# A change to a kernel

A Trainium2 kernel in raw Bass. Each change is traced through the code before it is run; then its result is given, and at the end why.

## The inputs

From the reference program:

~~~python
kernel_name = 'mk_gnn_resnorm_d2_gnn_r8_790b30'
~~~

The reference program's inputs, by name, type and shape:

~~~text
x: float32 [1250, 1024]
src: int32 [20000]
dst: int32 [20000]
L0_gnn_W_self0: float32 [1024, 1024]
L0_gnn_W_neigh0: float32 [1024, 1024]
L0_gnn_b0: float32 [1024]
L0_gnn_W_self1: float32 [1024, 1024]
L0_gnn_W_neigh1: float32 [1024, 1024]
L0_gnn_b1: float32 [1024]
L1_gnn_W: float32 [1024, 1024]
L1_gnn_b: float32 [1024]
~~~

## The kernel

This version passes the check below. Parts that the changes do not touch are left out, as marked.

~~~python
from contextlib import ExitStack
import concourse.bass as bass
from concourse import mybir
P = 128
PSUM_COLS = 512
WINDOW = 48
NO_NODE = 4095
SKIP = 1 << 22
KEY_SHIFT = 2048
EPS = 1e-5
F32 = mybir.dt.float32
F32R = mybir.dt.float32r
I32 = mybir.dt.int32
ACT = mybir.ActivationFunctionType
ALU = mybir.AluOpType
AX_X = mybir.AxisListType.X
def build(nc, x, src, dst, w_self0, w_neigh0, b0, w_self1, w_neigh1, b1, w_gcn, b_gcn, out):
    N, D = x.shape
    E = src.shape[0]
    NT = -(-N // P)
    LAST = N - (NT - 1) * P
    KD = D // P
    NC = D // PSUM_COLS
    EP = 125
    EC = E // EP
    BATCH = EC // NT
    SLOTS = 2
    PAIRS = NT // SLOTS
    BLOCK = NT * P
    CELLS = NT * P * BLOCK
    HALO = EC + 2 * WINDOW
    PAIR_KEYS = BLOCK // EC
    ZEROS = 2 * P
    KEY_LOAD = 1000
    assert E == EP * EC and EC % NT == 0 and NT % SLOTS == 0 and KD % SLOTS == 0
    assert E % KEY_LOAD == 0 and KEY_LOAD % PAIR_KEYS == 0 and KEY_LOAD <= D
    assert BATCH * WINDOW <= BLOCK and N < KEY_SHIFT - 1 and SKIP > CELLS
# ... lines 38 to 43 stand in the diff
            return ctx.enter_context(nc.sbuf_tensor(name, shape, dt))
        def sem(name):
            return ctx.enter_context(nc.semaphore(name))
        def dram(name, shape, dt=F32):
            return nc.dram_tensor(name, shape, dt, kind="Internal").ap()
# ... lines 49 to 54 stand in the diff
        u_hi = sb("u_hi", [P, NT, D], F32R)
        u_lo = sb("u_lo", [P, NT, D], F32R)
        w_hi = sb("w_hi", [P, KD, D], F32R)
        w_lo = sb("w_lo", [P, KD, D], F32R)
        xt_hi = sb("xt_hi", [P, SLOTS, D], F32R)
        xt_lo = sb("xt_lo", [P, SLOTS, D], F32R)
        adj = sb("adj", [P, SLOTS, BLOCK], F32R)
        ones = sb("ones", [P, 2], F32R)
        xin = sb("xin", [P, SLOTS, D], F32)
        raw = sb("raw", [P, SLOTS, D], F32)
        outb = sb("outb", [P, SLOTS, D], F32)
        bias = sb("bias", [P, D], F32)
        zeros = sb("zeros", [P, ZEROS], F32)
        ident = sb("ident", [P, P], F32)
        key = sb("key", [P, HALO], F32)
# ... lines 70 to 75 stand in the diff
        mult_slot = sb("mult_slot", [P, SLOTS, BATCH], F32)
        bad = sb("bad", [P, 4], F32)
        flag = sb("flag", [P, 2], I32)
        dinv = sb("dinv", [P, NT], F32)
        degc = sb("degc", [P, SLOTS], F32)
        dsum = sb("dsum", [P, NT], F32)
        dpart = sb("dpart", [P, SLOTS, NT], F32)
        dsqrt = sb("dsqrt", [P, NT], F32)
        dscale = sb("dscale", [P, NT], F32)
# ... lines 85 to 100 stand in the diff
        edges_in = sem("edges_in")
        halo_set = sem("halo_set")
        ident_zero = sem("ident_zero")
        ident_ready = sem("ident_ready")
        ones_ready = sem("ones_ready")
# ... lines 106 to 111 stand in the diff
        flag_ready = sem("flag_ready")
        keys_out = sem("keys_out")
        keys_in = sem("keys_in")
        keys_used = sem("keys_used")
        pair_eq = sem("pair_eq")
        pair_sum = sem("pair_sum")
        same = sem("same")
        batch_ready = sem("batch_ready")
        batch_copied = sem("batch_copied")
# ... lines 121 to 127 stand in the diff
        xt_turned = sem("xt_turned")
        xt_hi_done = sem("xt_hi_done")
        xt_lo_done = sem("xt_lo_done")
        w_hi_done = sem("w_hi_done")
        w_lo_done = sem("w_lo_done")
        w_used = sem("w_used")
        acc_full = sem("acc_full")
        acc_free = sem("acc_free")
        u_hi_done = sem("u_hi_done")
        u_lo_done = sem("u_lo_done")
        res_done = sem("res_done")
        deg_step = sem("deg_step")
        dsum_zero = sem("dsum_zero")
# ... lines 141 to 159 stand in the diff
        def rows(t):
            return LAST if isinstance(t, int) and t == NT - 1 else P
        def tiles(eng, body):
            with eng.Fori(0, PAIRS - 1) as i:
                for s in range(SLOTS):
# ... lines 165 to 170 stand in the diff
            return buf[:, :, bass.ds(c * P, P)]
        block = ctx.enter_context(nc.Block())
# ... lines 173 to 195 stand in the diff
                    sp.wait_ge(dsum_part, NT)
# ... lines 197 to 261 stand in the diff
                            sp.wait_ge(scattered[s], 16 * EC // SLOTS)
# ... lines 263 to 269 stand in the diff
            for s in range(SLOTS):
                sp.wait_ge(stored[s], 16 * ((STORE[GCN_AGG] + 1) * PAIRS + 1))
        @block.gpsimd
        def _(pool):
            nc.gpsimd.memset(e_dst[0:EP, :], NO_NODE).then_inc(halo_set, 1)
            nc.gpsimd.memset(e_src[0:EP, :], NO_NODE).then_inc(halo_set, 1)
# ... lines 276 to 280 left out
            pool.wait_ge(zeros_ready, 1)
            def clear(table, done):
# ... lines 283 to 289 stand in the diff
                    if scattered_before or not isinstance(i, int):
# ... lines 291 to 297 stand in the diff
                    for j in range(BATCH):
                        pool.indirect_dma_start(
                            table, bass.IndirectOffsetOnAxis(ap=idx_slot[0:EP, s, j:j + 1], axis=0),
                            mult_slot[0:EP, s, j:j + 1], None, bounds_check=CELLS - 1, oob_is_err=False,
                        ).then_inc(scattered[s], 16)
                for s in range(SLOTS):
                    batch(0, s)
# ... lines 305 to 310 stand in the diff
                pool.dma_start(keys_scr.rearrange("(p c) -> p c", c=EC), key[0:EP, WINDOW:WINDOW + EC]).then_inc(keys_out, 16)
                pool.wait_ge(keys_out, 16)
                spread = keys_scr.rearrange("(n k) -> n k", k=KEY_LOAD)
                with pool.Fori(0, E // KEY_LOAD) as n:
# ... lines 315 to 328 stand in the diff
                    act.wait_ge(wt_turned, c + 1)
# ... lines 330 to 344 stand in the diff
                elif q == SELF1:
                    act.wait_ge(res_done, t + 1)
                elif q == MEAN0:
                    act.wait_ge(relu_done, t + 1)
                else:
                    act.wait_ge(norm_done, (0 if q == MEAN1 else NT) + t + 1)
                n = rows(t) if q == GCN_AGG else P
                act.dma_start(results[q][bass.ds(t * P, n), :], outb[0:n, s, :]).then_inc(stored[s], 16)
            def evict(q, t, s):
                if q in (NEIGH0, NEIGH1):
                    act.wait_ge(acc_full, q * NT + t + 1)
                    nc.scalar.activation(row(u_hi, t), acc[:, s, :], ACT.Copy).then_inc(u_hi_done, 1)
                elif q == GCN_LIN:
                    act.wait_ge(acc_free, SLOTS + q * NT + t + 1)
                    nc.scalar.activation(row(u_hi, t), outb[:, s, :], ACT.Copy, scale=dscale[:, bass.ds(t, 1)]
                                         ).then_inc(u_hi_done, 1)
                else:
                    if q in (MEAN1, GCN_AGG):
                        act.wait_ge(mv_done, (0 if q == MEAN1 else NT) + t + 1)
                        nc.scalar.activation(std[:, s:s + 1], mv[:, s, 1:2], ACT.Sqrt, bias=eps[:, 0:1]).then_inc(std_done, 1)
                    store(q, t, s)
# ... lines 366 to 382 stand in the diff
                if q == MEAN0:
                    act.wait_ge(dsum_done, NT)
                    nc.scalar.activation(dsqrt[:, :], dsum[:, :], ACT.Sqrt, bias=1.0).then_inc(dsqrt_done, 1)
        @block.vector
        def _(dve):
            def turn_lo(l, t, s):
                dve.wait_ge(xt_hi_done, l * NT + t + 1)
                nc.vector.tensor_tensor(xt_lo[:, s, :], turned[:, :], xt_hi[:, s, :].bitcast(F32), ALU.subtract
                                        ).then_inc(xt_lo_done, 1)
            def split_lo(l, c, s):
                dve.wait_ge(w_hi_done, l * KD + c + 1)
                if l == LIN[GCN_LIN]:
# ... lines 395 to 401 stand in the diff
                def then_next(ins):
                    steps[0] += 1
                    ins.then_inc(prep, 1)
# ... lines 405 to 418 stand in the diff
                for index, r_hi, r_lo, s_hi, s_lo in ((idx_in, dst_hi, dst_lo, src_hi, src_lo),
                                                      (idx_out, src_hi, src_lo, dst_hi, dst_lo)):
                    at = index[0:EP, :]
                    then_next(nc.vector.scalar_tensor_tensor(at, s_hi, float(P), r_lo, ALU.mult, ALU.add))
                    then_next(nc.vector.scalar_tensor_tensor(at, s_lo, float(BLOCK), at, ALU.mult, ALU.add))
                    then_next(nc.vector.scalar_tensor_tensor(at, r_hi, float(P * BLOCK), at, ALU.mult, ALU.add))
                dve.wait_ge(bad_summed, 1)
# ... lines 426 to 431 stand in the diff
                            c = n * (KEY_LOAD // PAIR_KEYS) + m
                            eq = adj[0:EP, 1, :].rearrange("p (e k) -> p e k", k=PAIR_KEYS)
                            mine = key[0:EP, own].unsqueeze(2).broadcast_to([EP, EC, PAIR_KEYS])
                            all_of = bias[0:EP, bass.ds(m * PAIR_KEYS, PAIR_KEYS)].unsqueeze(1).broadcast_to([EP, EC, PAIR_KEYS])
# ... lines 436 to 448 stand in the diff
                own = key[0:EP, bass.ds(b * BATCH + WINDOW, BATCH)].unsqueeze(2).broadcast_to([EP, BATCH, WINDOW])
                for k, (first, found) in enumerate(((0, before), (WINDOW + 1, behind))):
                    near = windows(key[0:EP, bass.ds(b * BATCH + first, BATCH)])
                    nc.vector.tensor_tensor(eq, own, near, ALU.is_equal).then_inc(same, 1)
                    dve.wait_ge(same, b * STEPS + 2 * k + 1)
                    nc.vector.tensor_reduce(found, eq.bitcast(F32), AX_X, ALU.add).then_inc(same, 1)
                    dve.wait_ge(same, b * STEPS + 2 * k + 2)
                nc.vector.scalar_tensor_tensor(times, before, 1.0, behind, ALU.add, ALU.add).then_inc(same, 1)
                nc.vector.tensor_scalar(skip, before, 0.0, float(SKIP), ALU.is_gt, ALU.mult).then_inc(same, 1)
                dve.wait_ge(same, b * STEPS + 6)
# ... lines 459 to 464 stand in the diff
                return bass.AP(tensor=ap.tensor, offset=ap.offset, ap=[*ap.ap, [1, WINDOW]])
            def degrees(t, s):
                nc.vector.tensor_scalar(degc[:, s:s + 1], count[:, s, 0:1], 1.0, None, ALU.max).then_inc(deg_step, 1)
                dve.wait_ge(deg_step, 2 * t + 1)
                nc.vector.reciprocal(dinv[:, bass.ds(t, 1)], degc[:, s:s + 1]).then_inc(deg_step, 1)
# ... lines 470 to 472 left out
                nc.vector.tensor_tensor(dsum[:, :], dsum[:, :], dpart[:, s, :], ALU.add).then_inc(dsum_done, 1)
                dve.wait_ge(dsum_done, t + 1)
                dve.wait_ge(deg_step, 2 * t + 2)
            def norm(q, t, s):
                n = (0 if q == MEAN1 else NT) + t + 1
                for c in range(NC):
                    nc.vector.bn_stats(stats[:, s, c, :], outb[:, s, c * PSUM_COLS:(c + 1) * PSUM_COLS]).then_inc(stats_done, 1)
# ... lines 480 to 490 stand in the diff
                    dve.wait_ge(u_hi_done, (0 if q == NEIGH0 else NT) + t + 1)
                    nc.vector.tensor_tensor(row(u_lo, t), acc[:, s, :], row(u_hi, t).bitcast(F32), ALU.subtract).then_inc(acc_free, 1)
                    return
                dve.wait_ge(acc_full, q * NT + t + 1)
                if q in STORE:
                    dve.wait_ge(stored[s], 16 * (STORE[q] * PAIRS + pair + 1))
                elif q == GCN_LIN:
                    dve.wait_ge(stored[s], 16 * ((STORE[MEAN1] + 1) * PAIRS + 1))
                if q in biases:
                    dve.wait_ge(bias_full, 16 * (list(biases).index(q) + 1))
# ... lines 501 to 555 stand in the diff
                    if q in AGG and q + 1 in LIN and chunk is not None:
# ... lines 557 to 574 stand in the diff
                ins.then_inc(wt_turned, 1)
# ... lines 576 to 589 stand in the diff
                    for a, right in ((left[0], w_hi), (left[0], w_lo), (left[1], w_hi)):
                        for n in range(NC):
                            cols = slice(n * PSUM_COLS, (n + 1) * PSUM_COLS)
                            ins = nc.tensor.matmul(acc[:, s, cols], a, right[:, k, cols], start=(k == 0 and right is w_hi and a is left[0]),
                                                   stop=(k == KD - 1 and a is left[1]))
                    if k == KD - 1:
                        ins.then_inc(acc_full, 1)
                    elif s == SLOTS - 1:
                        ins.then_inc(w_used, 1)
            def aggregate(q, t, pair, s, chunk, exact):
                def typed(ap):
# ... lines 601 to 611 stand in the diff
                        nc.tensor.matmul(count[:, s, 0:2], a, typed(ones[0:n_k, :]), start=(k == 0), stop=(k == NT - 1))
                    for part in (u_hi, u_lo):
                        for n in range(NC):
                            cols = slice(n * PSUM_COLS, (n + 1) * PSUM_COLS)
                            ins = nc.tensor.matmul(acc[:, s, cols], a, typed(part[0:n_k, k, cols]),
                                                   start=(k == 0 and part is u_hi), stop=(k == NT - 1 and part is u_lo))
                ins.then_inc(acc_full, 1)
# ... lines 619 to 621 left out
            pe.wait_ge(ones_ready, 2)
            turn_tile(NEIGH0, 0, 0, 0)
            pe.wait_ge(bad_ready, 1)
            nc.tensor.matmul(count[0:1, 0, 0:1], bad[0:EP, 0:1], ones_f[0:EP, :], start=True, stop=True).then_inc(bad_summed, 1)
            for q in range(8):
                if q in LIN:
                    tiles(pe, lambda t, pair, s, chunk, q=q: linear(q, t, pair, s))
                    continue
# ... lines 630 to 637 stand in the diff
                    tiles(pe, lambda t, pair, s, chunk, q=q: aggregate(q, t, pair, s, chunk, False))
# ... lines 639 to 656 left out
~~~

## The check

Each version is built for the chip and then run in the instruction-level simulator with its race detector on. The run must end, and the outputs must be finite and agree with the reference within bounds. A version can fail by a data race, a semaphore race, a deadlock, NaN or inf, wrong values, a read of memory that it has not written, or a refusal by the build. The simulator fills memory that was never written with NaN and refuses most reads of bytes that still belong to an earlier tile. The race detector takes semaphore waits and drains, with what follows from them, as order. Queue order serves between TensorE's matmuls and transposes, except in the row-tile case below; on another engine it does not order a compute instruction's write after an earlier compute instruction's read, whatever the distance. It also counts as data races, when nothing orders them, two engines on one PSUM bank and 32-partition quadrant, reads included; two matmuls from different row tiles of one tiling mode into one bank and quadrant; and two Pool instructions in which different Q7 cores both read or both write the same 16 partitions, the cores being counted from each operand's start partition. A wait on an engine's compute instruction covers its earlier compute instructions. Most reads of SBUF or PSUM bytes last written under another tensor's name are refused, padding included.

## Change 1, to the kernel above

~~~diff
--- before.py
+++ after.py
@@ -38,6 +38,8 @@
     NEIGH0, SELF0, MEAN0, NEIGH1, SELF1, MEAN1, GCN_LIN, GCN_AGG = range(8)
     LIN = {NEIGH0: 0, SELF0: 1, NEIGH1: 2, SELF1: 3, GCN_LIN: 4}
     AGG = {MEAN0: 0, MEAN1: 1, GCN_AGG: 2}
+    TURN = {NEIGH0: 0, NEIGH1: 1, GCN_LIN: 2}
+    XIN = {NEIGH0: 0, MEAN0: 1, NEIGH1: 2, SELF1: 3, MEAN1: 4, GCN_LIN: 5, GCN_AGG: 6}
     STORE = {SELF0: 0, MEAN0: 1, SELF1: 2, MEAN1: 3, GCN_AGG: 4}
     with ExitStack() as ctx:
         def sb(name, shape, dt):
@@ -49,6 +51,8 @@
         self_scr = dram("self_scr", [NT * P, D])
         h_scr = dram("h_scr", [NT * P, D])
         y_scr = dram("y_scr", [NT * P, D])
+        xt_hi_scr = dram("xt_hi_scr", [NT * P, D])
+        xt_lo_scr = dram("xt_lo_scr", [NT * P, D])
         keys_scr = dram("keys_scr", [E])
         adj_in = dram("adj_in", [CELLS, 1])
         adj_out = dram("adj_out", [CELLS, 1])
@@ -70,6 +74,8 @@
         idx_in = sb("idx_in", [P, EC], I32)
         idx_out = sb("idx_out", [P, EC], I32)
         mult = sb("mult", [P, EC], F32)
+        loops = sb("loops", [P, EC], F32)
+        ones_nt = sb("ones_nt", [P, NT], F32)
         pairs = sb("pairs", [P, EC], F32)
         repeat = sb("repeat", [P, 4, BATCH], F32)
         idx_slot = sb("idx_slot", [P, SLOTS, BATCH], I32)
@@ -85,16 +91,18 @@
         stats = sb("stats", [P, SLOTS, NC, 6], F32)
         mv = sb("mv", [P, SLOTS, 2], F32)
         std = sb("std", [P, SLOTS], F32)
+        var = sb("var", [P, SLOTS], F32)
         rstd = sb("rstd", [P, SLOTS], F32)
         eps = sb("eps", [P, 1], F32)
         scrap_dve = sb("scrap_dve", [P, 1], F32)
         scrap_pool = sb("scrap_pool", [P, 1], F32)
         ones_f = sb("ones_f", [P, 1], F32)
-        e_dst = outb[:, 0, 0:HALO].bitcast(I32)
-        e_src = outb[:, 0, HALO:2 * HALO].bitcast(I32)
-        part = [outb[:, 1, i * EC:(i + 1) * EC].bitcast(I32) for i in range(4)]
-        sums = [outb[:, 0, 2 * HALO + i * EC:2 * HALO + (i + 1) * EC] for i in range(2)]
-        assert 2 * HALO + 2 * EC <= D and 4 * EC <= D
+        e_dst = bias[:, 0:HALO].bitcast(I32)
+        e_src = bias[:, HALO:2 * HALO].bitcast(I32)
+        e_part = [*(bias[:, 2 * HALO + i * EC:2 * HALO + (i + 1) * EC].bitcast(I32) for i in range(3)), mult[:, :].bitcast(I32)]
+        falls, long = (idx[:, :].bitcast(F32) for idx in (idx_in, idx_out))
+        assert 2 * HALO + 3 * EC <= D
+        raw_slots = [raw[:, 0, :], raw[:, 1, :], outb[:, 0, :], outb[:, 1, :]]
         acc = ctx.enter_context(nc.psum_tensor("acc", [P, SLOTS, D], F32))
         turned = ctx.enter_context(nc.psum_tensor("turned", [P, D], F32))
         count = ctx.enter_context(nc.psum_tensor("count", [P, SLOTS, PSUM_COLS], F32))
@@ -106,6 +114,7 @@
         zeros_ready = sem("zeros_ready")
         cleared_in = sem("cleared_in")
         cleared_out = sem("cleared_out")
+        diagonal_set = sem("diagonal_set")
         prep = sem("prep")
         bad_ready = sem("bad_ready")
         bad_summed = sem("bad_summed")
@@ -121,7 +130,9 @@
         scattered = [sem(f"scattered{s}") for s in range(SLOTS)]
         wt_turned = sem("wt_turned")
         xin_full = [sem(f"xin_full{s}") for s in range(SLOTS)]
-        raw_full = [sem(f"raw_full{s}") for s in range(SLOTS)]
+        raw_full = [sem(f"raw_full{s}") for s in range(2 * SLOTS)]
+        xt_stored = [sem(f"xt_stored{s}") for s in range(SLOTS)]
+        xt_full = [sem(f"xt_full{s}") for s in range(SLOTS)]
         adj_full = [sem(f"adj_full{s}") for s in range(SLOTS)]
         stored = [sem(f"stored{s}") for s in range(SLOTS)]
         bias_full = sem("bias_full")
@@ -141,19 +152,16 @@
         dsum_part = sem("dsum_part")
         dsum_done = sem("dsum_done")
         dsqrt_done = sem("dsqrt_done")
-        dscale_done = sem("dscale_done")
+        dscale_step = sem("dscale_step")
         relu_done = sem("relu_done")
-        loop_added = sem("loop_added")
-        z_done = sem("z_done")
         stats_done = sem("stats_done")
         mv_done = sem("mv_done")
         std_done = sem("std_done")
-        rstd_done = sem("rstd_done")
+        rstd_step = sem("rstd_step")
         norm_done = sem("norm_done")
         eps_ready = sem("eps_ready")
-        sources = {NEIGH0: x, SELF0: x, MEAN0: self_scr, NEIGH1: h_scr, SELF1: h_scr, MEAN1: self_scr,
-                   GCN_LIN: y_scr, GCN_AGG: y_scr}
-        made_by = {MEAN0: SELF0, NEIGH1: MEAN0, SELF1: MEAN0, MEAN1: SELF1, GCN_LIN: MEAN1, GCN_AGG: MEAN1}
+        sources = {NEIGH0: x, MEAN0: self_scr, NEIGH1: h_scr, SELF1: x, MEAN1: self_scr, GCN_LIN: y_scr, GCN_AGG: y_scr}
+        made_by = {MEAN0: SELF0, NEIGH1: MEAN0, MEAN1: SELF1, GCN_LIN: MEAN1, GCN_AGG: MEAN1}
         results = {SELF0: self_scr, MEAN0: h_scr, SELF1: self_scr, MEAN1: y_scr, GCN_AGG: out}
         weights = [w_neigh0, w_self0, w_neigh1, w_self1, w_gcn]
         biases = {SELF0: b0, SELF1: b1, GCN_LIN: b_gcn}
@@ -165,6 +173,15 @@
                     body(i * SLOTS + s, i, s, i * SLOTS + s)
             for s in range(SLOTS):
                 body(NT - SLOTS + s, PAIRS - 1, s, None)
+        def raw_slot(l, c):
+            return c % (2 * SLOTS) if l in (LIN[NEIGH0], LIN[SELF0], LIN[SELF1]) else c % SLOTS
+        def raw_count(l, c):
+            before = sum(raw_slot(m, d) == raw_slot(l, c) for m in range(l) for d in range(KD))
+            return before + sum(raw_slot(l, d) == raw_slot(l, c) for d in range(c + 1))
+        def raw_wait(l, c, s):
+            if isinstance(c, int):
+                return 16 * raw_count(l, c)
+            return 16 * raw_count(l, s) + 8 * (c - s)
         def row(buf, t):
             return buf[:, bass.ds(t, 1), :].rearrange("p a d -> p (a d)")
         def turned_part(buf, c):
@@ -173,23 +190,41 @@
         @block.sync
         def _(sp):
             def load_weights(l, c, s):
-                if l == LIN[GCN_LIN] and isinstance(c, int) and c < SLOTS:
-                    sp.wait_ge(res_done, NT - SLOTS + s + 1)
-                elif l > 0 or c >= SLOTS:
+                if not isinstance(c, int):
                     sp.wait_ge(w_lo_done, l * KD + c - SLOTS + 1)
-                sp.dma_start(raw[:, s, :], weights[l][bass.ds(c * P, P), :]).then_inc(raw_full[s], 16)
+                elif raw_slot(l, c) >= SLOTS and c < 2 * SLOTS:
+                    if l == LIN[SELF0]:
+                        sp.wait_ge(w_lo_done, LIN[SELF0] * KD)
+                    elif l == LIN[SELF1]:
+                        sp.wait_ge(stored[s % SLOTS], 16 * ((STORE[MEAN0] + 1) * PAIRS + 1))
+                elif raw_count(l, c) > 1:
+                    chunks = [m * KD + d for m in range(l + 1) for d in range(KD)
+                              if m * KD + d < l * KD + c and raw_slot(m, d) == raw_slot(l, c)]
+                    sp.wait_ge(w_lo_done, chunks[-1] + 1)
+                slot = s if not isinstance(c, int) else raw_slot(l, c)
+                sp.dma_start(raw_slots[slot], weights[l][bass.ds(c * P, P), :]).then_inc(raw_full[slot], 16)
             def load_tile(q, t, pair, s):
-                before, t_before = (q, t - SLOTS) if not isinstance(t, int) or t >= SLOTS else (q - 1, NT - SLOTS + s)
-                if before == GCN_AGG:
-                    sp.wait_ge(z_done, t_before + 1)
-                elif before in LIN:
-                    sp.wait_ge(xt_turned, LIN[before] * NT + t_before + 1)
+                before, t_before = q, t - SLOTS
+                if isinstance(t, int) and t < SLOTS:
+                    before = next((p for p in XIN if XIN[p] == XIN[q] - 1), None)
+                    t_before = NT - SLOTS + s
+                if before in TURN:
+                    sp.wait_ge(xt_turned, TURN[before] * NT + t_before + 1)
+                elif before == SELF1:
+                    sp.wait_ge(res_done, t_before + 1)
                 elif before in AGG:
                     sp.wait_ge(acc_free, SLOTS + before * NT + t_before + 1)
                 if q in made_by:
                     sp.wait_ge(stored[s], 16 * (STORE[made_by[q]] * PAIRS + pair + 2))
                 n = rows(t) if sources[q] is x else P
                 sp.dma_start(xin[0:n, s, :], sources[q][bass.ds(t * P, n), :]).then_inc(xin_full[s], 16)
+            def load_turned(q, t, s):
+                sp.wait_ge(acc_full, q * NT + t - SLOTS + 1)
+                if isinstance(t, int) and t < SLOTS:
+                    for b in range(SLOTS):
+                        sp.wait_ge(xt_stored[b], 16 + 32 * (TURN[q - 1] + 1) * PAIRS)
+                for scr, buf in ((xt_hi_scr, xt_hi), (xt_lo_scr, xt_lo)):
+                    sp.dma_start(buf[:, s, :].bitcast(F32), scr[bass.ds(t * P, P), :]).then_inc(xt_full[s], 16)
             def load_adj(q, t, s):
                 if isinstance(t, int) and t < SLOTS and q != MEAN0:
                     sp.wait_ge(acc_full, ({MEAN1: MEAN0, GCN_AGG: MEAN1}[q] + 1) * NT)
@@ -197,65 +232,48 @@
                 table = (adj_out if q == GCN_AGG else adj_in).rearrange("(a p b) o -> a p (b o)", p=P, b=BLOCK)
                 sp.dma_start(adj[:, s, :].bitcast(F32), table[bass.ds(t, 1), :, :].rearrange("a p b -> (a p) b")
                              ).then_inc(adj_full[s], 16)
-            def load_residual(t, s):
-                if isinstance(t, int) and t < SLOTS:
-                    sp.wait_ge(w_lo_done, (LIN[SELF1] + 1) * KD)
-                else:
-                    sp.wait_ge(res_done, t - SLOTS + 1)
-                n = rows(t)
-                sp.dma_start(raw[0:n, s, :], x[bass.ds(t * P, n), :]).then_inc(raw_full[s], 16)
             def load_bias(q):
                 if q == SELF0:
                     sp.wait_ge(flag_ready, 2)
                 else:
                     sp.wait_ge(acc_free, SLOTS + ({SELF1: SELF0, GCN_LIN: SELF1}[q] + 1) * NT)
                 sp.dma_start(bias[:, :], biases[q].rearrange("(a d) -> a d", a=1).broadcast_to([P, D])).then_inc(bias_full, 16)
-            def first_tiles(q):
-                for s in range(SLOTS):
-                    load_tile(q, s, 0, s)
-                    if q in AGG:
-                        load_adj(q, s, s)
-                        if q + 1 in LIN:
-                            load_weights(LIN[q + 1], s, s)
-                    if q == SELF1:
-                        load_residual(s, s)
+            def tile(q, t, pair, s):
+                if q in XIN:
+                    load_tile(q, t, pair, s)
+                if q in (SELF0, SELF1):
+                    load_turned(q, t, s)
+                if q in AGG:
+                    load_adj(q, t, s)
+                    if q + 1 in LIN and not (isinstance(t, int) and t >= KD):
+                        load_weights(LIN[q + 1], t, s)
             def other_tiles(q):
-                def body(t, pair, s):
-                    load_tile(q, t, pair, s)
-                    if q in AGG:
-                        load_adj(q, t, s)
-                        if q + 1 in LIN and not isinstance(t, int):
-                            load_weights(LIN[q + 1], t, s)
-                    if q == SELF1:
-                        load_residual(t, s)
                 with sp.Fori(1, PAIRS - 1) as i:
                     for s in range(SLOTS):
-                        body(i * SLOTS + s, i, s)
+                        tile(q, i * SLOTS + s, i, s)
                 for s in range(SLOTS):
-                    body(NT - SLOTS + s, PAIRS - 1, s)
+                    tile(q, NT - SLOTS + s, PAIRS - 1, s)
+            load_tile(NEIGH0, 0, 0, 0)
+            for c in range(2 * SLOTS):
+                load_weights(0, c, c)
             sp.wait_ge(halo_set, 2)
             for ids, where in ((dst, e_dst), (src, e_src)):
                 grid = ids.rearrange("(p c) -> p c", c=EC)
                 sp.dma_start(where[0:EP, WINDOW:WINDOW + EC], grid).then_inc(edges_in, 16)
                 sp.dma_start(where[1:EP, 0:WINDOW], grid[0:EP - 1, EC - WINDOW:EC]).then_inc(edges_in, 16)
                 sp.dma_start(where[0:EP - 1, WINDOW + EC:HALO], grid[1:EP, 0:WINDOW]).then_inc(edges_in, 16)
-            load_tile(NEIGH0, 0, 0, 0)
-            for c in range(KD):
-                load_weights(0, c, c % SLOTS)
-                if c == 1:
-                    load_tile(NEIGH0, 1, 0, 1)
+            for c in range(2 * SLOTS, KD):
+                load_weights(0, c, c)
+            load_tile(NEIGH0, 1, 0, 1)
             other_tiles(NEIGH0)
             for q in range(1, 8):
                 if q in LIN and q - 1 in LIN:
-                    for c in range(SLOTS):
+                    for c in range(2 * SLOTS):
                         load_weights(LIN[q], c, c)
-                    for s in range(SLOTS):
-                        load_tile(q, s, 0, s)
-                    for c in range(SLOTS, KD):
-                        load_weights(LIN[q], c, c % SLOTS)
-                    if q == SELF1:
-                        for s in range(SLOTS):
-                            load_residual(s, s)
+                    tile(q, 0, 0, 0)
+                    for c in range(2 * SLOTS, KD):
+                        load_weights(LIN[q], c, c)
+                    tile(q, 1, 0, 1)
                 else:
                     if q == MEAN0:
                         for s in range(SLOTS):
@@ -263,7 +281,8 @@
                     if q == GCN_AGG:
                         for s in range(SLOTS):
                             sp.wait_ge(scattered[s], 16 * EC)
-                    first_tiles(q)
+                    for s in range(SLOTS):
+                        tile(q, s, 0, s)
                 if q in biases:
                     load_bias(q)
                 other_tiles(q)
@@ -283,7 +302,7 @@
                 blocks = table.rearrange("(a p b) o -> a p (b o)", p=P, b=BLOCK)
                 for a in range(NT):
                     pool.dma_start(blocks[a].rearrange("p (c z) -> p c z", z=ZEROS), zeros[:, :].unsqueeze(1).broadcast_to([P, BLOCK // ZEROS, ZEROS])).then_inc(done, 16)
-            def scatter(table, cleared, index, scattered_before):
+            def scatter(table, cleared, index, counts, scattered_before):
                 def batch(i, s):
                     b = i * SLOTS + s
                     pool.wait_ge(batch_ready, b + 1)
@@ -291,7 +310,7 @@
                         pool.wait_ge(scattered[s], (i + scattered_before * PAIRS) * (16 * BATCH))
                     cols = bass.ds(b * BATCH, BATCH)
                     nc.gpsimd.tensor_copy(idx_slot[0:EP, s, :], index[0:EP, cols]).then_inc(batch_copied, 1)
-                    nc.gpsimd.tensor_copy(mult_slot[0:EP, s, :], mult[0:EP, cols]).then_inc(batch_copied, 1)
+                    nc.gpsimd.tensor_copy(mult_slot[0:EP, s, :], counts[0:EP, cols]).then_inc(batch_copied, 1)
                     pool.wait_ge(cleared, 16 * NT)
                     pool.wait_ge(batch_copied, (b + 1 + scattered_before * NT) * 2)
                     nc.gpsimd.tensor_tensor(scrap_pool[0:EP, :], mult_slot[0:EP, s, 0:1], mult_slot[0:EP, s, 0:1], ALU.add)
@@ -305,6 +324,9 @@
                 with pool.Fori(1, PAIRS) as i:
                     for s in range(SLOTS):
                         batch(i, s)
+            pool.wait_ge(ones_ready, 3)
+            pool.wait_ge(raw_full[raw_slot(0, KD - 1)], raw_wait(0, KD - 1, 0))
+            clear(adj_in, cleared_in)
             pool.wait_ge(flag_ready, 1)
             general = pool.value_load(flag[0:1, 0:1], min_val=0, max_val=1)
             with pool.If(general > 0):
@@ -315,14 +337,21 @@
                     pool.wait_ge(keys_used, n * (KEY_LOAD // PAIR_KEYS) + 1)
                     pool.dma_start(bias[0:EP, 0:KEY_LOAD], spread[bass.ds(n, 1), :].broadcast_to([EP, KEY_LOAD])
                                    ).then_inc(keys_in, 16)
-            clear(adj_in, cleared_in)
-            scatter(adj_in, cleared_in, idx_in, 0)
+            scatter(adj_in, cleared_in, idx_in, mult, 0)
             clear(adj_out, cleared_out)
-            scatter(adj_out, cleared_out, idx_out, 1)
+            pool.wait_ge(cleared_out, 16 * NT)
+            diagonal = bass.AP(tensor=adj_out.tensor, offset=0, ap=[[BLOCK + 1, P], [P * BLOCK + P, NT]])
+            pool.dma_start(diagonal, ones_nt[:, :], allow_slow_non_contiguous=True).then_inc(diagonal_set, 16)
+            pool.wait_ge(diagonal_set, 16)
+            scatter(adj_out, cleared_out, idx_out, loops, 1)
         @block.scalar
         def _(act):
             def turn_hi(l, t, s):
                 act.wait_ge(xt_turned, l * NT + t + 1)
+                if l < TURN[GCN_LIN]:
+                    act.wait_ge(xt_stored[s], 16 + 32 * l * PAIRS + 16 * (t - s))
+                else:
+                    act.wait_ge(xt_stored[s], 16 + 32 * TURN[GCN_LIN] * PAIRS)
                 nc.scalar.activation(xt_hi[:, s, :], turned[:, :], ACT.Copy).then_inc(xt_hi_done, 1)
             def split_hi(l, c, s):
                 if l == LIN[GCN_LIN]:
@@ -330,15 +359,19 @@
                     nc.scalar.activation(turned_part(w_hi, c), turned[:, :].rearrange("p (k o) -> p k o", k=KD), ACT.Copy
                                          ).then_inc(w_hi_done, 1)
                     return
-                act.wait_ge(raw_full[s], 16 * ((l * KD + c) // SLOTS + 1) if isinstance(c, int)
-                            else 8 * (l * KD + c - s) + 16)
+                slot = raw_slot(l, c) if isinstance(c, int) else s
+                act.wait_ge(raw_full[slot], raw_wait(l, c, s))
                 if l == LIN[NEIGH1]:
                     act.wait_ge(acc_full, (SELF0 + 1) * NT)
                 elif l > 0 and c < KD - 1:
                     act.wait_ge(w_used, (l * PAIRS - 1) * (KD - 1) + c + 1)
                 elif l > 0:
                     act.wait_ge(acc_full, {LIN[SELF0]: SELF0, LIN[SELF1]: SELF1}[l] * NT)
-                nc.scalar.activation(row(w_hi, c), raw[:, s, :], ACT.Copy).then_inc(w_hi_done, 1)
+                nc.scalar.activation(row(w_hi, c), raw_slots[slot], ACT.Copy).then_inc(w_hi_done, 1)
+            def store_turned(l, t, s):
+                act.wait_ge(xt_lo_done, l * NT + t + 1)
+                for scr, buf in ((xt_hi_scr, xt_hi), (xt_lo_scr, xt_lo)):
+                    act.dma_start(scr[bass.ds(t * P, P), :], buf[:, s, :].bitcast(F32)).then_inc(xt_stored[s], 16)
             def store(q, t, s):
                 if q == SELF0:
                     act.wait_ge(acc_free, SLOTS + q * NT + t + 1)
@@ -366,17 +399,23 @@
             act.wait_ge(eps_ready, 1)
             turn_hi(0, 0, 0)
             for c in range(KD):
-                split_hi(0, c, c % SLOTS)
+                split_hi(0, c, c)
+            store_turned(0, 0, 0)
             for q in range(8):
                 def body(t, pair, s, chunk, q=q):
-                    if q in LIN and not (isinstance(t, int) and t == NT - 1):
-                        turn_hi(LIN[q], t + 1, 1 - s)
-                    elif isinstance(t, int) and t == NT - 1 and q + 1 in LIN:
-                        turn_hi(LIN[q + 1], 0, 0)
-                        if q in LIN:
-                            for c in range(KD):
-                                split_hi(LIN[q + 1], c, c % SLOTS)
+                    last = isinstance(t, int) and t == NT - 1
+                    if q in TURN and not last:
+                        turn_hi(TURN[q], t + 1, 1 - s)
+                    elif last and q + 1 in TURN:
+                        turn_hi(TURN[q + 1], 0, 0)
+                    elif last and q + 1 in LIN:
+                        for c in range(KD):
+                            split_hi(LIN[q + 1], c, c)
                     evict(q, t, s)
+                    if q in (NEIGH0, NEIGH1) and not last:
+                        store_turned(TURN[q], t + 1, 1 - s)
+                    elif last and q + 1 == NEIGH1:
+                        store_turned(TURN[q + 1], 0, 0)
                     if q in AGG and q + 1 in LIN and chunk is not None:
                         split_hi(LIN[q + 1], chunk, s)
                 tiles(act, body)
@@ -395,7 +434,8 @@
                     nc.vector.tensor_tensor(turned_part(w_lo, c), turned[:, :].rearrange("p (k o) -> p k o", k=KD),
                                             turned_part(w_hi, c).bitcast(F32), ALU.subtract).then_inc(w_lo_done, 1)
                 else:
-                    nc.vector.tensor_tensor(row(w_lo, c), raw[:, s, :], row(w_hi, c).bitcast(F32), ALU.subtract
+                    slot = raw_slot(l, c) if isinstance(c, int) else s
+                    nc.vector.tensor_tensor(row(w_lo, c), raw_slots[slot], row(w_hi, c).bitcast(F32), ALU.subtract
                                             ).then_inc(w_lo_done, 1)
             def edge_list():
                 steps = [0]
@@ -405,14 +445,15 @@
                     dve.wait_ge(prep, steps[0])
                 dve.wait_ge(edges_in, 16 * 6)
                 own = slice(WINDOW, WINDOW + EC)
-                dst_hi, dst_lo, src_hi, src_lo = (p[0:EP, :] for p in part)
+                dst_hi, dst_lo, src_hi, src_lo = (p[0:EP, :] for p in e_part)
                 nc.vector.scalar_tensor_tensor(key[0:EP, :], e_dst[0:EP, :], float(KEY_SHIFT), e_src[0:EP, :],
                                                ALU.mult, ALU.add)
-                falls, long = (v[0:EP, :] for v in sums)
-                nc.vector.tensor_tensor(falls, e_dst[0:EP, WINDOW + 1:WINDOW + 1 + EC], e_dst[0:EP, own], ALU.is_lt)
-                then_next(nc.vector.tensor_tensor(long, e_dst[0:EP, 2 * WINDOW:2 * WINDOW + EC], e_dst[0:EP, own], ALU.is_le))
-                then_next(nc.vector.tensor_tensor(falls, falls, long, ALU.add))
-                nc.vector.tensor_reduce(bad[0:EP, 0:1], falls, AX_X, ALU.add).then_inc(bad_ready, 1)
+                nc.vector.tensor_tensor(falls[0:EP, :], e_dst[0:EP, WINDOW + 1:WINDOW + 1 + EC], e_dst[0:EP, own], ALU.is_lt)
+                then_next(nc.vector.tensor_tensor(long[0:EP, :], e_dst[0:EP, 2 * WINDOW:2 * WINDOW + EC], e_dst[0:EP, own], ALU.is_le))
+                then_next(nc.vector.tensor_tensor(falls[0:EP, :], falls[0:EP, :], long[0:EP, :], ALU.add))
+                nc.vector.tensor_tensor(loops[0:EP, :], e_dst[0:EP, own], e_src[0:EP, own], ALU.is_equal)
+                then_next(nc.vector.tensor_reduce(bad[0:EP, 0:1], falls[0:EP, :], AX_X, ALU.add))
+                nc.vector.memset(bad[0:EP, 2:3], 0.0).then_inc(bad_ready, 1)
                 for ids, hi, lo in ((e_dst, dst_hi, dst_lo), (e_src, src_hi, src_lo)):
                     nc.vector.tensor_scalar(hi, ids[0:EP, own], 7, None, ALU.logical_shift_right)
                     then_next(nc.vector.tensor_scalar(lo, ids[0:EP, own], P - 1, None, ALU.bitwise_and))
@@ -426,6 +467,7 @@
                 nc.vector.tensor_scalar(flag[0:1, 0:1], count[0:1, 0, 0:1], 0.0, None, ALU.is_gt).then_inc(flag_ready, 1)
                 dve.wait_ge(flag_ready, 1)
                 general = dve.value_load(flag[0:1, 0:1], min_val=0, max_val=1)
+                found = outb[0:EP, 0, 0:EC]
                 with dve.If(general > 0):
                     with dve.Fori(0, E // KEY_LOAD) as n:
                         with dve.Fori(0, KEY_LOAD // PAIR_KEYS) as m:
@@ -436,13 +478,13 @@
                             dve.wait_ge(keys_in, (n + 1) * 16)
                             nc.vector.tensor_tensor(eq, mine, all_of, ALU.is_equal).then_inc(keys_used, 1)
                             dve.wait_ge(keys_used, c + 2)
-                            nc.vector.tensor_reduce(sums[0][0:EP, :], eq.bitcast(F32), AX_X, ALU.add).then_inc(pair_eq, 1)
+                            nc.vector.tensor_reduce(found, eq.bitcast(F32), AX_X, ALU.add).then_inc(pair_eq, 1)
                             dve.wait_ge(pair_eq, c + 1)
-                            nc.vector.tensor_tensor(pairs[0:EP, :], pairs[0:EP, :], sums[0][0:EP, :], ALU.add).then_inc(pair_sum, 1)
+                            nc.vector.tensor_tensor(pairs[0:EP, :], pairs[0:EP, :], found, ALU.add).then_inc(pair_sum, 1)
                             dve.wait_ge(pair_sum, c + 1)
                 nc.vector.memset(bad[0:EP, 1:2], 0.0).then_inc(flag_ready, 1)
             def repeats(b):
-                STEPS = 8
+                STEPS = 9
                 cols = bass.ds(b * BATCH, BATCH)
                 before, behind, times, skip = (repeat[0:EP, k, :] for k in range(4))
                 eq = adj[0:EP, 1, 0:BATCH * WINDOW].rearrange("p (c w) -> p c w", w=WINDOW)
@@ -459,6 +501,8 @@
                 nc.vector.tensor_tensor(mult[0:EP, cols], times, pairs[0:EP, cols], ALU.max).then_inc(same, 1)
                 nc.vector.tensor_tensor(idx_out[0:EP, cols], idx_out[0:EP, cols], skip, ALU.add).then_inc(same, 1)
                 dve.wait_ge(same, b * STEPS + 8)
+                nc.vector.tensor_tensor(loops[0:EP, cols], loops[0:EP, cols], mult[0:EP, cols], ALU.add).then_inc(same, 1)
+                dve.wait_ge(same, b * STEPS + 9)
                 nc.vector.tensor_tensor(idx_in[0:EP, cols], idx_in[0:EP, cols], skip, ALU.add).then_inc(batch_ready, 1)
                 dve.wait_ge(batch_ready, b + 1)
             def windows(ap):
@@ -480,11 +524,23 @@
                 dve.wait_ge(stats_done, n * NC)
                 nc.vector.memset(scrap_dve[:, :], 0.0)
                 nc.vector.bn_aggr(mv[:, s, :], stats[:, s, :, :]).then_inc(mv_done, 1)
+                dve.wait_ge(mv_done, n)
+                nc.vector.tensor_scalar(var[:, s:s + 1], mv[:, s, 1:2], EPS, None, ALU.add).then_inc(rstd_step, 1)
                 dve.wait_ge(std_done, n)
-                nc.vector.reciprocal(rstd[:, s:s + 1], std[:, s:s + 1]).then_inc(rstd_done, 1)
-                dve.wait_ge(rstd_done, n)
+                nc.vector.reciprocal(rstd[:, s:s + 1], std[:, s:s + 1]).then_inc(rstd_step, 1)
+                newton(rstd[:, s:s + 1], var[:, s:s + 1], std[:, s:s + 1], rstd_step, n * 6 - 4)
                 nc.vector.tensor_scalar(outb[:, s, :], outb[:, s, :], mv[:, s, 0:1], rstd[:, s:s + 1], ALU.subtract, ALU.mult
                                         ).then_inc(norm_done, 1)
+            def newton(root, value, spare, step, done):
+                dve.wait_ge(step, done)
+                nc.vector.tensor_tensor(spare, root, root, ALU.mult).then_inc(step, 1)
+                dve.wait_ge(step, done + 1)
+                nc.vector.tensor_tensor(spare, spare, value, ALU.mult).then_inc(step, 1)
+                dve.wait_ge(step, done + 2)
+                nc.vector.tensor_scalar(spare, spare, -0.5, 1.5, ALU.mult, ALU.add).then_inc(step, 1)
+                dve.wait_ge(step, done + 3)
+                nc.vector.tensor_tensor(root, root, spare, ALU.mult).then_inc(step, 1)
+                dve.wait_ge(step, done + 4)
             def evict(q, t, pair, s):
                 z = outb[:, s, :]
                 if q in (NEIGH0, NEIGH1):
@@ -501,55 +557,50 @@
                     nc.vector.tensor_tensor(z, acc[:, s, :], bias[:, :], ALU.add).then_inc(acc_free, 1)
                 if q == SELF1:
                     dve.wait_ge(acc_free, SLOTS + q * NT + t + 1)
-                    dve.wait_ge(raw_full[s], 16 * ((LIN[SELF1] + 1) * KD // SLOTS + pair + 1))
-                    nc.vector.tensor_tensor(z, z, raw[:, s, :], ALU.add).then_inc(res_done, 1)
+                    dve.wait_ge(xin_full[s], 16 * (XIN[q] * PAIRS + pair + 1))
+                    nc.vector.tensor_tensor(z, z, xin[:, s, :], ALU.add).then_inc(res_done, 1)
                 elif q == GCN_LIN:
                     dve.wait_ge(u_hi_done, 2 * NT + t + 1)
                     nc.vector.scalar_tensor_tensor(row(u_lo, t), z, dscale[:, bass.ds(t, 1)], row(u_hi, t).bitcast(F32),
                                                    ALU.mult, ALU.subtract).then_inc(u_lo_done, 1)
-                elif q in (MEAN0, MEAN1):
+                elif q in AGG:
                     if q == MEAN0:
                         degrees(t, s)
-                    dve.wait_ge(xin_full[s], 16 * (q * PAIRS + pair + 1))
-                    nc.vector.scalar_tensor_tensor(z, acc[:, s, :], dinv[:, bass.ds(t, 1)], xin[:, s, :], ALU.mult, ALU.add
+                    scale = dscale if q == GCN_AGG else dinv
+                    dve.wait_ge(xin_full[s], 16 * (XIN[q] * PAIRS + pair + 1))
+                    nc.vector.scalar_tensor_tensor(z, acc[:, s, :], scale[:, bass.ds(t, 1)], xin[:, s, :], ALU.mult, ALU.add
                                                    ).then_inc(acc_free, 1)
                     dve.wait_ge(acc_free, SLOTS + q * NT + t + 1)
                     if q == MEAN0:
                         nc.vector.tensor_scalar(z, z, 0.0, None, ALU.max).then_inc(relu_done, 1)
                     else:
                         norm(q, t, s)
-                elif q == GCN_AGG:
-                    nc.vector.tensor_tensor(z, acc[:, s, :], row(u_hi, t).bitcast(F32), ALU.add).then_inc(acc_free, 1)
-                    dve.wait_ge(acc_free, SLOTS + q * NT + t + 1)
-                    nc.vector.tensor_tensor(z, z, row(u_lo, t).bitcast(F32), ALU.add).then_inc(loop_added, 1)
-                    dve.wait_ge(loop_added, t + 1)
-                    dve.wait_ge(xin_full[s], 16 * (q * PAIRS + pair + 1))
-                    nc.vector.scalar_tensor_tensor(z, z, dscale[:, bass.ds(t, 1)], xin[:, s, :], ALU.mult, ALU.add).then_inc(z_done, 1)
-                    dve.wait_ge(z_done, t + 1)
-                    norm(q, t, s)
             nc.vector.memset(eps[:, :], EPS).then_inc(eps_ready, 1)
             nc.vector.memset(ones[:, :].bitcast(F32), 1.0).then_inc(ones_ready, 1)
             nc.vector.memset(ones_f[:, :], 1.0).then_inc(ones_ready, 1)
+            nc.vector.memset(ones_nt[:, :], 1.0).then_inc(ones_ready, 1)
             nc.vector.memset(dsum[:, :], 0.0).then_inc(dsum_zero, 1)
             nc.vector.memset(pairs[:, :], 0.0).then_inc(keys_used, 1)
             for s in range(SLOTS):
                 nc.vector.memset(degc[:, s:s + 1], 0.0).then_inc(acc_free, 1)
                 nc.vector.memset(std[:, s:s + 1], 0.0).then_inc(stored[s], 16)
+                nc.vector.memset(rstd[:, s:s + 1], 0.0).then_inc(xt_stored[s], 16)
             dve.wait_ge(dsum_zero, 1)
             dve.wait_ge(keys_used, 1)
             turn_lo(0, 0, 0)
             for c in range(KD):
-                split_lo(0, c, c % SLOTS)
+                split_lo(0, c, c)
             edge_list()
             for q in range(8):
                 def body(t, pair, s, chunk, q=q):
-                    if q in LIN and not (isinstance(t, int) and t == NT - 1):
-                        turn_lo(LIN[q], t + 1, 1 - s)
-                    elif isinstance(t, int) and t == NT - 1 and q + 1 in LIN:
-                        turn_lo(LIN[q + 1], 0, 0)
-                        if q in LIN:
-                            for c in range(KD):
-                                split_lo(LIN[q + 1], c, c % SLOTS)
+                    last = isinstance(t, int) and t == NT - 1
+                    if q in TURN and not last:
+                        turn_lo(TURN[q], t + 1, 1 - s)
+                    elif last and q + 1 in TURN:
+                        turn_lo(TURN[q + 1], 0, 0)
+                    elif last and q + 1 in LIN:
+                        for c in range(KD):
+                            split_lo(LIN[q + 1], c, c)
                     if q == NEIGH0:
                         repeats(t)
                     evict(q, t, pair, s)
@@ -557,18 +608,19 @@
                         split_lo(LIN[q + 1], chunk, s)
                 tiles(dve, body)
                 if q == MEAN0:
+                    nc.vector.tensor_scalar(dsum[:, :], dsum[:, :], 1.0, None, ALU.add).then_inc(dscale_step, 1)
                     dve.wait_ge(dsqrt_done, 1)
-                    nc.vector.reciprocal(dscale[:, :], dsqrt[:, :]).then_inc(dscale_done, 1)
-                    dve.wait_ge(dscale_done, 1)
+                    nc.vector.reciprocal(dscale[:, :], dsqrt[:, :]).then_inc(dscale_step, 1)
+                    newton(dscale[:, :], dsum[:, :], dsqrt[:, :], dscale_step, 2)
         @block.tensor
         def _(pe):
             def turn_tile(q, t, pair, s):
-                pe.wait_ge(xin_full[s], 16 * (q * PAIRS + pair + 1))
+                pe.wait_ge(xin_full[s], 16 * (XIN[q] * PAIRS + pair + 1))
                 for k in range(KD):
                     ins = nc.tensor.transpose(turned[:, k * P:(k + 1) * P], xin[:, s, k * P:(k + 1) * P], ident[:, :])
                 ins.then_inc(xt_turned, 1)
             def turn_weights(c, s):
-                pe.wait_ge(raw_full[s], 8 * (LIN[GCN_LIN] * KD + c - s) + 16 * (PAIRS + 1))
+                pe.wait_ge(raw_full[s], raw_wait(LIN[GCN_LIN], c, s))
                 pe.wait_ge(w_lo_done, LIN[GCN_LIN] * KD + c)
                 for k in range(KD):
                     ins = nc.tensor.transpose(turned[:, k * P:(k + 1) * P], raw[:, s, k * P:(k + 1) * P], ident[:, :])
@@ -576,14 +628,14 @@
             def linear(q, t, pair, s):
                 l = LIN[q]
                 last = isinstance(t, int) and t == NT - 1
-                pe.wait_ge(xt_lo_done, l * NT + t + 1)
+                if q in TURN:
+                    pe.wait_ge(xt_lo_done, TURN[q] * NT + t + 1)
+                else:
+                    pe.wait_ge(xt_full[s], 32 * ((0 if q == SELF0 else PAIRS) + pair + 1))
                 pe.wait_ge(acc_free, q * NT + t + 1)
                 for k in range(KD):
-                    if k == KD // 2:
-                        if not last:
-                            turn_tile(q, t + 1, pair + s, 1 - s)
-                        elif q + 1 in LIN:
-                            turn_tile(q + 1, 0, 0, 0)
+                    if k == KD // 2 and q in TURN and not last:
+                        turn_tile(q, t + 1, pair + s, 1 - s)
                     if s == 0:
                         pe.wait_ge(w_lo_done, l * KD + (k + 1 if l != LIN[GCN_LIN] else KD))
                     left = [part[:, s, k * P:(k + 1) * P] for part in (xt_hi, xt_lo)]
@@ -601,11 +653,13 @@
                     return ap.bitcast(F32) if exact else ap
                 pe.wait_ge(acc_free, q * NT + t + 1)
                 pe.wait_ge(adj_full[s], 16 * (AGG[q] * PAIRS + pair + 1))
-                if isinstance(t, int) and t == NT - 1 and q + 1 in LIN:
-                    if q == MEAN1:
-                        pe.wait_ge(w_lo_done, (LIN[GCN_LIN] + 1) * KD)
-                    turn_tile(q + 1, 0, 0, 0)
                 for k in range(NT):
+                    if k == NT // 2 and isinstance(t, int) and t == NT - 1 and q + 1 in LIN:
+                        if q == MEAN1:
+                            pe.wait_ge(w_lo_done, (LIN[GCN_LIN] + 1) * KD)
+                        turn_tile(q + 1, 0, 0, 0)
+                    if q == GCN_AGG and s == 0:
+                        pe.wait_ge(u_lo_done, k + 1)
                     n_k = rows(k)
                     a = typed(adj[0:n_k, s, k * P:(k + 1) * P])
                     if q == MEAN0:
@@ -630,8 +684,6 @@
                 if q == MEAN0:
                     pe.wait_ge(flag_ready, 2)
                     general = pe.value_load(flag[0:1, 0:1], min_val=0, max_val=1)
-                if q == GCN_AGG:
-                    pe.wait_ge(u_lo_done, NT)
                 with pe.If(general > 0):
                     tiles(pe, lambda t, pair, s, chunk, q=q: aggregate(q, t, pair, s, chunk, True))
                 with pe.Else():
~~~

### Trace

1. The hunks in order.
 - TURN and XIN tables: only NEIGH0, NEIGH1 and GCN_LIN turn tiles; `xin` is loaded for seven stages.
 - DRAM `xt_hi_scr`, `xt_lo_scr`; SBUF `loops`, `ones_nt`, `var`.
 - Edge scratch moves from `outb` to `bias`, `mult`, `idx_in`, `idx_out`; `raw_slots` makes `outb` raw slots 2 and 3.
 - Semaphores `diagonal_set`, `xt_stored`, `xt_full`, `dscale_step`, `rstd_step`; `raw_full` grows to four.
 - SP: new `load_weights`, `load_tile`, `load_turned`; `load_residual` is gone.
 - Pool: early clear of `adj_in`, a diagonal DMA into `adj_out`, `loops` as scatter counts.
 - ACT: `turn_hi` waits on `xt_stored`; `store_turned` is added.
 - DVE: `loops`, Newton steps on `rstd` and `dscale`, an add on `dsum`, residual from `xin`.
 - PE: `xt_full` waits, transposes in mid-group, per-k `u_lo_done`.

2. Sizes. PSUM gives 12D + 4096 <= 16384, which D = 1024 meets exactly; KD = 8, NC = 2. Chunks run over tiles 0..NT-3, so NT = KD + 2 = 10, PAIRS = 5, BLOCK = 1280. The pair view needs 1280 = EC * PAIR_KEYS, and KEY_LOAD must divide by PAIR_KEYS, which EC = 160 meets, with E = 20000, BATCH = 16, HALO = 256. The new assert: 512 + 480 = 992 <= 1024.
 SBUF bytes: u 81920, w 65536, xt 16384, adj 10240, xin/raw/outb 24576, bias 4096, zeros 1024, ident 512, key 1024, idx 1280, mult, loops and pairs 1920, repeat 256, slots 256, the small ones about 480. The total is about 209500, plus some hundreds of bytes for padding, under about 208 KiB (224 KiB less the 16 KiB scratch, by the Trainium skill's page on SBUF). It fits.

3. Can `raw_full` counts slip? Slots 0 and 1 get 2, 2, 4, 2, 4 loads over layers 0..4; slots 2 and 3 get 2, 2, 0, 2, 0. For GCN_LIN, `raw_wait(4, c, s)` = 16 * 11 + 8 * (c - s): 176 at c = s, 192 at c = s + 2. Ten loads came before, so 11 is the first. Reuse: layer 0, c = 4 waits `w_lo_done` 1; layer 3, c = 0 waits 23 (layer 2, c = 6); layer 4, c = 0 waits 29 (layer 3, c = 4). The counts agree.

4. Is `outb` free when weights land in it? Layer 1, c = 2 waits only `w_lo_done` 8, yet `found` is written in `outb` after that in `edge_list`. SP reaches this load after loading NEIGH0 tile 9, which waits `xt_turned` 8; tile 7 is turned inside PE tile 6, which waited `acc_free` 7, an evict that DVE issues after `edge_list`. Ordered. Layer 3, c = 2 waits `stored` 16 * 11, exactly 1 + 5 (SELF0) + 5 (MEAN0). The later write of z into `outb` waits `acc_full`, which follows PE's wait on all of `w_lo_done`. Closed.

5. Edge scratch. `falls` in `idx_in` is reduced with `then_next` before the index overwrites it. `bad_ready` sits on the later memset and covers the reduce. `src_lo` in `mult` is consumed before `repeats` writes `mult`. The key DMA into `bias` follows `flag_ready` 1, and `load_bias(SELF0)` follows `flag_ready` 2; both come after the last read of `e_dst` and its parts.

6. xt spill. `xt_stored[s]` starts at 16 and gains 32 per tile. `turn_hi` for layer 0, t = 2, s = 0 waits 16 + 0 + 32 = 48, so tile 0's two stores are done. t = 8 waits 144, four tiles. Layer 1, t = 0 waits 176; GCN_LIN waits 336. `load_turned(SELF0, 0)` waits `acc_full` 9 and 176 in both slots; for SELF1 it waits 39 and 336. PE waits `xt_full` 32 at pair 0 and 192 at SELF1 pair 0. `turn_lo` follows `xt_hi_done`, which inherits ACT's wait. The spill counts are right.

7. Could the mid-group transposes deadlock? At MEAN1 tile 9, k = 5, PE needs `xin` of GCN_LIN tile 0. SP waits there on `acc_free` 2 + 50 + 9 = 61 (MEAN1 tile 8) and `stored[0]` 16 * 17 (pair 0). Neither needs tile 9's group to end. ACT and DVE turn before they evict tile 9. No cycle.

8. Pool. The diagonal has step 1281 over p and 128 * 1280 + 128 over tiles, so it hits cell (r, r). `ones_nt` is covered by `ones_ready` 3; the scatter follows `diagonal_set` 16. `loops` is final before `batch_ready`.

9. Newton on `rstd`: six increments per tile, two before `newton`, so done = 6n - 4, and at n = 1 it is 2. `std` slot s is rewritten by ACT only after `mv_done` two tiles on, which covers DVE's earlier instructions. Fine.

10. `dscale`, after MEAN0. ACT runs
 `act.wait_ge(dsum_done, NT)`, then `activation(dsqrt[:, :], dsum[:, :], ACT.Sqrt, bias=1.0).then_inc(dsqrt_done, 1)`.
 DVE runs
 `tensor_scalar(dsum[:, :], dsum[:, :], 1.0, None, ALU.add).then_inc(dscale_step, 1)`, then `dve.wait_ge(dsqrt_done, 1)`.
 So DVE rewrites `dsum` in place. Is ACT's read ordered before that write? The only signal after the read is `dsqrt_done`, and its wait stands after the write. Is the write ordered before the read? The add increments only `dscale_step`, which ACT never waits on; `dsum_done` reaches 10 in the degrees of tile 9, before the add.

11. Could an earlier wait order them? For tile 9, DVE does the degrees, the evict and the ReLU with `relu_done` 10; chunk is None, so no `split_lo` follows, and the add is next. ACT waits `relu_done` 10 for the store, issues the DMA and then the Sqrt. Both engines are released at about the same moment and nothing joins them. The Trainium skill's overview page says the engines run in parallel and meet only through semaphores. This is an unordered read against a write over `dsum` [128, 10]. In the earlier code DVE did not write `dsum` here, and its `reciprocal` followed `dsqrt_done`.

12. By value, a lost race would give sqrt(deg + 2), which one Newton step repairs only partly. The ordering fault does not depend on the schedule and lies on the straight path after MEAN0. Nothing found earlier in the run fails. The forecast is a data race on `dsum` between the ACT Sqrt and the DVE add.

Verdict before the run: it fails with a data race (chance of passing: 4 in 100).

### Result

The version failed with a data race.

~~~text
RaceCondition: Single-core race (core 0)
READ(dsum) without proper synchronization with prior op WRITE(dsum) which is DVE instruction #247, but this READ is only synchronized with DVE instructions through #246.
Prior Instruction I-2175 : DVE TensorScalarPtr out=[dt.float32@dsum_set:[[10, 128], [1, 10]]] in=[dt.float32@dsum_set:[[10, 128], [1, 10]], 1] op0=AluOpType.add reverse0=False op1=AluOpType.bypass reverse1=False apply_transpose=False is_tensor_scalar_addr=False is_scalar_tensor_tensor=False is_tensor_tensor_scan=False negate_second_output=False  update:S[dscale_step]++1
Current Instruction I-1383 : ACT Activation wait:S[dsum_done]>=10 out=[dt.float32@dsqrt_set:[[10, 128], [1, 10]]] in=[dt.float32@dsum_set:[[10, 128], [1, 10]], 1, 1, 0] func=ActivationFunctionType.Sqrt  update:S[dsqrt_done]++1
~~~

## Trying a fix

Steps 10 and 11 found it: the DVE add behind `dscale_step` is DVE instruction #247, writing `dsum`, and the ACT Sqrt, I-1383, is synchronized only through #246 by `dsum_done` at 10. The repair puts the add behind the existing wait on `dsqrt_done`.

~~~diff
--- before.py
+++ after.py
@@ -609,6 +609,6 @@
                 tiles(dve, body)
                 if q == MEAN0:
+                    dve.wait_ge(dsqrt_done, 1)
                     nc.vector.tensor_scalar(dsum[:, :], dsum[:, :], 1.0, None, ALU.add).then_inc(dscale_step, 1)
-                    dve.wait_ge(dsqrt_done, 1)
                     nc.vector.reciprocal(dscale[:, :], dsqrt[:, :]).then_inc(dscale_step, 1)
                     newton(dscale[:, :], dsum[:, :], dsqrt[:, :], dscale_step, 2)
~~~

The Sqrt raises `dsqrt_done` after reading `dsum`, so the add now follows that read. ACT needs only `dsum_done`, so no cycle arises. The add and the reciprocal still raise `dscale_step` to 2 before `newton`, which uses deg + 1 with the root of deg + 1. No space or count changes. The remaining risk is a later fault in the spill, the diagonal or the normalisation that this early stop hid. Chance of passing: 82 in 100.

The patched version passed the check.

The run confirms that the add behind `dsqrt_done` cures the race; the patched version was not run on a chip. The add gives up its overlap with the Sqrt.

In the cause, "synchronized only through #246 by `dsum_done` at 10" credits the wrong semaphore: the evict and ReLU follow that increment, so #246 likely comes through `relu_done` 10. In the forecast, "ACT needs only `dsum_done`" omits `relu_done` 10 and `xt_lo_done` 11, also raised before the add.

## Why change 1 failed

A write must be ordered against another engine's read of the same bytes by a wait that stands before the later of the two. In the kernel before the change, DVE wrote nothing to `dsum` at this point.

A chip is exposed too: the skill pages say the engines are independent and meet only through semaphores. ACT could read sums before, after or during the add. A read after it yields sqrt(dsum + 2), with `dsum` as it stood before the add, which one Newton step does not fully correct; no such run is shown.

The trace in hindsight. The forecast was right. Step 10 decided it, and step 11 excluded an earlier join. Step 11 leaves out the two `store_turned` DMAs that ACT issues between its store and the Sqrt; their wait is for `xt_lo_done` 11, raised by DVE before the evict of tile 9, so they add no order and the step's conclusion holds. The patched version, which differs only in the order of the add and the wait on `dsqrt_done`, leaves the places of steps 2 to 9 as they were, so its pass shows that the check finds no fault there on the branches that its inputs take.

To carry over. When a change adds a write, in place or not, to bytes that another engine reads, look for a semaphore wait that orders the new write itself against that read: an older wait on the previous writer of those bytes does not by itself cover it, and neither does the writer's own wait if it comes after the new write.
